# A change to a kernel

A Trainium2 kernel in raw Bass. Each change is traced through the code before it is run; then its result is given, and at the end why.

## The inputs

From the reference program:

~~~python
kernel_name = 'mk_adaln_ffn_d1_seqx_r4_7d5846'
~~~

The reference program's inputs, by name, type and shape:

~~~text
x: float32 [64, 64, 1024]
cond_128: float32 [64, 128]
L0_cond_W0: float32 [128, 128]
L0_cond_b0: float32 [128]
L0_cond_W1: float32 [128, 128]
L0_cond_b1: float32 [128]
L0_cond_W2: float32 [128, 8]
L0_cond_b2: float32 [8]
L0_cond_weight: float32 [8, 64, 64, 1]
L0_cond_bias_k: float32 [8, 64]
L0_ffn_weight: float32 [1024, 1024]
L0_ffn_bias: float32 [1024]
L0_ffn_lora_A: float32 [3, 16, 1024]
L0_ffn_lora_B: float32 [3, 1024, 16]
L0_ffn_lora_start_indices: int32 [4]
~~~

## The kernel

This version passes the check below. Parts that the changes do not touch are left out, as marked.

~~~python
from contextlib import ExitStack
import concourse.bass as bass
from concourse import mybir
BATCH = 64
CHAN = 64
HID = 1024
EMB = 128
NMIX = 8
NLORA = 3
RANK = 16
P = 128
SLOTS = P // CHAN
TILES = BATCH // SLOTS
PAIRS = TILES // 2
KC = HID // P
LR = NLORA * RANK
COLS = HID + LR
HK = KC // 2
HC = COLS // 2
PART = HC // 2
NPART = 2
XC = HK * P
A_AT = HC - LR
B11, B21, T2, T3, T1, B22, T4 = range(7)
NOPS = 7
OPS = ("P1", "P2", "P6", "P7", "P5", "P3", "P4")
LEFT = {"P1": "A11", "P2": "A12", "P6": "S2", "P7": "S3", "P5": "S1", "P3": "S4", "P4": "A22"}
RIGHT = {"P1": B11, "P2": B21, "P6": T2, "P7": T3, "P5": T1, "P3": B22, "P4": T4}
PLACE = {"A11": 0, "S1": 0, "A12": 1, "S4": 1, "S2": 2, "S3": 3, "A22": 4}
NPLACE = 5
PRODS = NPART * len(OPS)
SUMS = ("S1", "S3", "S2", "S4")
PLAIN_PAIRS = 2
FIRST_X = ((0, 0), (1, 0), (0, 1), (1, 1))
FIRST_PLACE = {(0, 0): 0, (0, 1): 1, (1, 1): 2, (1, 0): 3}
PLAIN = [[(i, j, n) for n in order for j in range(2) for i in range(2)] for order in ((0, 1), (1, 0))]
NPLAIN = len(PLAIN[0])
B_BLOCKS = [(0, 0), (1, 0), (0, 1), (1, 1)]
PIECE_KC = 2
PIECES = [(b, c) for b in B_BLOCKS for c in range(0, HK, PIECE_KC)]
QUADS = ("11", "21", "12", "22")
HALF = 512
NH = HID // HALF
HALVES = [slice(h * HALF, (h + 1) * HALF) for h in range(NH)]
WARM = (20, 5, 5, 15)
SR = SLOTS * RANK
GROUPS = 3
SLOT_ROWS = GROUPS * RANK
NCASE = NLORA + 1
MISC = GROUPS * SR
SUM_ROWS = GROUPS
BIAS = MISC + SLOTS * SUM_ROWS
UP_ROWS = BIAS + 2
TM_ROWS = BIAS - MISC
UP_DMAS = SLOTS * 2 + 1
UP_W = LR * HID // P
BIAS_W = HID // P
CASE_W = RANK * HID // P
CONST_PARTS = {"batch_of_row": TILES, "slots": GROUPS * SLOTS, "parity": SLOTS, "batches": BATCH, "low_rows": 1}
REP = P // NMIX
OSET = REP // SLOTS
OG = CHAN // OSET
COND_PARTS = {"cond": BATCH, "w0": P, "w1": P, "w2": NMIX, "b0": 1, "b1": 1}
WN = HID // P
WN_PLACES = 4
def adaln_ffn(nc, x, x_t, cond_pack, b2, mixw, bias_k, wa, up_b, b_rows, w_rows, a_rows, starts, consts, out):
# ... lines 67 to 69 left out
    ALU = mybir.AluOpType
    ACT = mybir.ActivationFunctionType
    AX_X = mybir.AxisListType.X
    up_dram = nc.dram_tensor("up_scratch", [NCASE, GROUPS, RANK * HID], F32, kind="Internal").ap()
    ws_dram = nc.dram_tensor("ws_scratch", [SUM_ROWS, NCASE, HID], F32, kind="Internal").ap()
    tm_dram = nc.dram_tensor("tm_scratch", [TM_ROWS, BATCH, CHAN], F32, kind="Internal").ap()
    mix_dram = nc.dram_tensor("mix_scratch", [TILES, P, CHAN], F32, kind="Internal").ap()
    bias_dram = nc.dram_tensor("bias_scratch", [2, HID], F32, kind="Internal").ap()
    ctx = ExitStack()
    with ctx:
        def sb(name, shape, dt=F32):
            return ctx.enter_context(nc.sbuf_tensor(name, shape, dt))
        def slab(name, size):
            sb(name, [P, size // 4])
            return nc.sbuf_base - size
        def at(name, shape, place, dt=F32):
            return nc.alloc_sbuf_tensor_at(name, shape, dt, offset=place)
        def ps(name, shape):
            return ctx.enter_context(nc.psum_tensor(name, shape, F32))
        def sem(name):
            return ctx.enter_context(nc.semaphore(name))
        wa_hi = sb("wa_hi", [P, NOPS, HK, HC], F32R)
        w_place = slab("w_slab", NOPS * HK * HC * 4)
        wa_lo = at("wa_lo", [P, NOPS, HK, HC], w_place, F32R)
        w_raw = at("w_raw", [P, NOPS, HK, HC], w_place)
        RAW = {(0, 0): T1, (1, 0): T4, (0, 1): T3, (1, 1): T2}
        HI = {(0, 0): B11, (1, 0): B21, (0, 1): T4, (1, 1): B22}
# ... lines 97 to 106 left out
        cond_part, pos = {}, 0
# ... lines 108 to 110 left out
        h1 = at("h1", [P, BATCH], u_place + 1344)
        h2 = at("h2", [P, BATCH], u_place + 1600)
# ... lines 113 to 116 left out
        bias_k_sb = at("bias_k_sb", [NMIX, CHAN], u_place + 3840)
        agg_b_hi = at("agg_b_hi", [BATCH, CHAN], u_place + 4096, F32R)
        agg_b_lo = at("agg_b_lo", [BATCH, CHAN], u_place + 4352)
# ... lines 120 to 148 left out
        b2_sb = sb("b2_sb", [BATCH, NMIX])
# ... lines 150 to 175 left out
        acc_a, acc_x = group_a[:, :, 0:PART], group_x[:, :, 0:PART]
        cond_ps = t_ps
# ... lines 178 to 186 left out
        w_in = [sem(f"w_in{n}") for n in range(len(PIECES))]
        wn_in = [sem(f"wn_in{n}") for n in range(WN_PLACES)]
        cond_in = sem("cond_in")
        b2_in = sem("b2_in")
        mixw_in = sem("mixw_in")
        bias_k_in = sem("bias_k_in")
# ... lines 193 to 213 left out
        h1_ready = sem("h1_ready")
        h2_summed = sem("h2_summed")
        h2_ready = sem("h2_ready")
        logits_summed = sem("logits_summed")
# ... lines 218 to 225 left out
        agg_b_summed = sem("agg_b_summed")
        agg_b_hi_ready = sem("agg_b_hi_ready")
        agg_b_lo_ready = sem("agg_b_lo_ready")
# ... lines 229 to 250 left out
        w_hi_ready = sem("w_hi_ready")
        w_lo_ready = sem("w_lo_ready")
# ... lines 253 to 282 left out
        LAST = PAIRS - 1
        def is_pair(q, n):
            return isinstance(q, int) and q == n
        def all_pairs(engine, body):
            body(PLAIN_PAIRS)
            with engine.Fori(PLAIN_PAIRS + 1, LAST) as q:
                body(q)
            body(LAST)
        def prod_by(q, name, part=NPART - 1):
            return q * PRODS + (OPS.index(name) * NPART + part + 1 - PLAIN_PAIRS * PRODS)
        def sum_by(q, name):
            return q * len(SUMS) + (SUMS.index(name) + 1 - PLAIN_PAIRS * len(SUMS))
        def split_by(q):
            return q - (PLAIN_PAIRS - 1)
        def plain_by(q, i, j, n):
            return q * NPLAIN + PLAIN[q].index((i, j, n)) + 1
        def tile_by(q, i):
            return q * 2 + (2 - i)
        def blk_by(q, i):
            return q * 2 + (i + 1)
        def half_by(q, i, h):
            return q * 4 + (2 * i + h + 1)
        quad_at = {"11": (0, 0), "12": (0, 1), "21": (1, 0), "22": (1, 1)}
        def quad(part, name):
            i, n = quad_at[name]
            return part[:, i, n * HC:(n + 1) * HC].rearrange("p (n c) -> p n c", n=NPART)
        def x_half(i, j):
            return raw[:, i, j * XC:(j + 1) * XC]
        def left_raw(name):
            return {"A11": x_half(0, 0), "A12": x_half(0, 1), "A22": x_half(1, 1), "S1": s1_raw[:],
                    "S3": x_half(1, 0), "S2": x_half(0, 0), "S4": x_half(0, 1)}[name]
        @block.sync
        def _(sp):
            def load_first(q, k):
                i, j = FIRST_X[k]
                sp.dma_start(x_half(i, j), x_t[q][:, i, j * XC:(j + 1) * XC]).then_inc(x_first_in[k], 16)
            def load_w(n):
                (j, half), c = PIECES[n]
                sp.dma_start(w_raw[:, RAW[j, half], c:c + PIECE_KC, :], wa[B_BLOCKS.index((j, half))][:, c:c + PIECE_KC, :]).then_inc(w_in[n], 16)
            def load_wn(n):
                place = n % WN_PLACES
                if n >= WN_PLACES:
                    sp.wait_ge(wn_summed, n - WN_PLACES + 1)
                if n == 0:
                    sp.dma_start(wn_sb[0:LR, 0, :], a_rows).then_inc(wn_in[0], 16)
                else:
                    sp.dma_start(wn_sb[:, place, :], w_rows[n - 1]).then_inc(wn_in[place], 16)
            def load_blk(j, i):
                for b in range(SLOTS):
                    own = slice(b * CHAN, (b + 1) * CHAN)
                    sp.dma_start(blk_f[own, i, own], mix_dram[j][own, :]).then_inc(blk_in[i], 16)
            def case_of(j, slot):
                return sp.value_load(case_i[0:1, bass.ds(j * SLOTS + slot, 1)], min_val=0, max_val=NCASE - 1)
            def fill_ranks(j, i, cases):
                for slot, case in enumerate(cases):
                    sp.dma_start(b_sel[slot * SLOT_ROWS:(slot + 1) * SLOT_ROWS, i, :].bitcast(F32),
                                 up_dram[bass.ds(case, 1), :, :].rearrange("c g (r o) -> (c g r) o", o=HID)).then_inc(up_in[i], 16)
                sp.dma_start(t_parts[MISC:BIAS, i, :].bitcast(F32),
                             tm_dram.rearrange("n b c -> n (b c)")[:, bass.ts(j, P)]).then_inc(up_in[i], 16)
            def fill_sums(i, cases):
                for slot, case in enumerate(cases):
                    lo = MISC + slot * SUM_ROWS
                    sp.dma_start(b_sel[lo:lo + SUM_ROWS, i, :].bitcast(F32),
                                 ws_dram[:, bass.ds(case, 1), :].rearrange("g c o -> (g c) o")).then_inc(up_in[i], 16)
            def load_x(j, i):
                sp.dma_start(xo[:, i, :], x[j]).then_inc(x_in[i], 16)
            def load_raw(q):
                sp.dma_start(x_half(0, 0), x_t[q][:, 0, 0:XC]).then_inc(raw_in, 16)
                sp.dma_start(raw[:, 1, :], x_t[q][:, 1, :]).then_inc(raw_in, 16)
            def load_raw12(q):
                sp.dma_start(x_half(0, 1), x_t[q][:, 0, XC:]).then_inc(raw12_in, 16)
            sp.dma_start(cond_all[:], cond_pack).then_inc(cond_in, 16)
            load_first(0, 0)
            load_w(0)
            load_w(1)
            load_first(0, 1)
            sp.dma_start(b2_sb[:], b2.to_broadcast([BATCH, NMIX])).then_inc(b2_in, 16)
            load_first(0, 2)
            load_first(0, 3)
            load_w(2)
            load_w(3)
            sp.dma_start(bias_k_sb[:], bias_k).then_inc(bias_k_in, 16)
            sp.dma_start(const_all[:], consts).then_inc(const_in, 16)
            sp.dma_start(starts_i[:], starts.to_broadcast([P, NLORA + 1])).then_inc(starts_in, 16)
            sp.dma_start(up_raw[:], up_b).then_inc(up_raw_in, 16)
            load_w(4)
            load_w(5)
            sp.wait_ge(mixw_cleared, 1)
            for b in range(SLOTS):
                sp.dma_start(mixw_sb[b * CHAN:(b + 1) * CHAN, :, b, :], mixw).then_inc(mixw_in, 16)
            load_w(6)
            load_w(7)
            load_wn(0)
            load_wn(1)
            for k in range(len(FIRST_X)):
                sp.wait_ge(x0_lo, k + 1)
                load_first(1, k)
            load_wn(2)
            sp.dma_start(b_cols[:], b_rows).then_inc(b_cols_in, 16)
            sp.wait_ge(up_hi_ready, 1)
            sp.wait_ge(up_lo_ready, 1)
# ... lines 384 to 388 left out
            for n, part in enumerate((up_hi, up_lo)):
                sp.dma_start(bias_dram[n, :].rearrange("(p f) -> p f", p=P), part[:, UP_W:].bitcast(F32)).then_inc(up_out, 16)
            load_wn(3)
            sp.wait_ge(ones_made, 1)
# ... lines 393 to 419 left out
            for g, part in enumerate((ws_hi, ws_hi, ws_lo)):
                sp.dma_start(ws_dram[g, :, :].rearrange("c (b o) -> (c b) o", o=P), part[:].bitcast(F32)).then_inc(ws_out, 16)
            for i in range(2):
                load_x(i, i)
# ... lines 424 to 426 left out
            def store(q, i):
                sp.wait_ge(half_added, half_by(q, i, 1))
                sp.dma_start(out[q * 2 + i], xo[:, i, :]).then_inc(stored[i], 16)
            def reload_blk(q):
                sp.wait_ge(t_mixed, q * 2)
                sp.wait_ge(blk_lo_ready, q * 2)
                for i in range(2):
                    load_blk(q * 2 + i, i)
            def refill(q, i):
                j = q * 2 + i
                cases = [case_of(j, slot) for slot in range(SLOTS)]
                sp.wait_ge(half_done, half_by(q - 1, i, 1))
                fill_ranks(j, i, cases)
                fill_sums(i, cases)
            def reload_x(q, i):
                sp.wait_ge(stored[i], q * 16)
                load_x(q * 2 + i, i)
            def first_tile(q):
                reload_blk(q)
                refill(q, 0)
                store(q - 1, 0)
                reload_x(q, 0)
            def second_tile(q):
                reload_x(q, 1)
                refill(q, 1)
            first_tile(1)
            def body(q):
                store(q - 2, 1)
                if not is_pair(q, LAST):
                    sp.wait_ge(xs_lo_ready["A22"], split_by(q))
                    load_raw(q + 1)
                second_tile(q - 1)
                if not is_pair(q, LAST):
                    sp.wait_ge(xs_lo_ready["S4"], split_by(q))
                    load_raw12(q + 1)
                first_tile(q)
# ... lines 463 to 473 left out
        def _(pool):
# ... lines 475 to 477 left out
            pool.affine_select(out=diag[:], in_=diag[:], compare_op=ALU.is_ge, fill=0.0, base=0,
                               pattern=[[-NMIX, REP]], channel_multiplier=1).then_inc(consts_begun, 1)
            pool.wait_ge(consts_begun, 2)
            pool.affine_select(out=diag[:], in_=diag[:], compare_op=ALU.is_ge, fill=0.0, base=NMIX - 1,
                               pattern=[[NMIX, REP]], channel_multiplier=-1).then_inc(diag_made, 1)
            pool.memset(ident[:], 0.0).then_inc(consts_begun, 1)
            pool.wait_ge(consts_begun, 3)
# ... lines 485 to 488 left out
        @block.scalar
        def _(act):
            def x_first_high(q, k):
                i, j = FIRST_X[k]
                act.wait_ge(x_first_in[k], (q + 1) * 16)
                if q > 0:
                    act.wait_ge(plain_done, max(plain_by(q - 1, i, j, n) for n in range(2)))
                act.activation(xs[:, FIRST_PLACE[i, j], 0, :], x_half(i, j), ACT.Copy).then_inc(x0_hi, 1)
            def w_high(n):
                b, c = PIECES[n]
                act.wait_ge(w_in[n], 16)
                act.activation(wa_hi[:, HI[b], c:c + PIECE_KC, :], w_raw[:, RAW[b], c:c + PIECE_KC, :], ACT.Copy).then_inc(w_hi_ready, 1)
            def t_op_high(k, made):
                act.wait_ge(w_sum_ready, made)
                act.activation(wa_hi[:, k, :, :], w_raw[:, k, :, :], ACT.Copy).then_inc(t_op_hi[k], 1)
            def left_high(q, name, free):
                if name in SUMS:
                    act.wait_ge(s_made, sum_by(q, name))
                elif name == "A12":
                    act.wait_ge(raw12_in, split_by(q) * 16)
                else:
                    act.wait_ge(raw_in, split_by(q) * 32)
                if free is not None:
                    act.wait_ge(prods, prod_by(*free))
                act.activation(xs[:, PLACE[name], 0, :], left_raw(name), ACT.Copy).then_inc(xs_hi_ready[name], 1)
            def left_high_first(name, i, j):
                act.wait_ge(plain_done, max(plain_by(PLAIN_PAIRS - 1, i, j, n) for n in range(2)))
                left_high(PLAIN_PAIRS, name, None)
            def z_high(name, source):
                act.activation(quad(z_hi, name), source, ACT.Copy).then_inc(z_hi_ready[name], 1)
            def copy_p1(q):
                act.wait_ge(prods, prod_by(q, "P1"))
                act.wait_ge(z_lo_ready["12"], q)
                act.wait_ge(p_ready[0], q)
                act.activation(u[:, 0, :, :], acc_a, ACT.Copy).then_inc(p1_copied, 1)
            def z11_high(q):
                act.wait_ge(c11_made, q)
                act.wait_ge(half_done, half_by(q - 1, 0, 1))
                z_high("11", u[:, 1, :, :])
            def z12_high(q):
                act.wait_ge(c12_made, q)
                act.wait_ge(half_done, half_by(q - 1, 0, 1))
                z_high("12", u[:, 0, :, :])
            def z22_high(q):
                act.wait_ge(c22_made, q)
                act.wait_ge(half_done, half_by(q - 1, 1, 1))
                z_high("22", c22_raw[:])
            def z21_high(q):
                act.wait_ge(c21_made, q * NPART)
                act.wait_ge(half_done, half_by(q - 1, 1, 1))
                z_high("21", u[:, 2, :, :])
            def blk_high(q, i):
                if not is_pair(q, 0):
                    act.wait_ge(half_done, half_by(q - 1, i, 1))
                act.wait_ge(blk_in[i], (q + 1) * 16 * SLOTS)
                act.activation(blk_hi[:, i, :], blk_f[:, i, :], ACT.Copy).then_inc(blk_hi_ready, 1)
            def t_high(q, i):
                act.wait_ge(t_mixed, tile_by(q, i))
                act.activation(t_parts[0:MISC, i, :], tile_ps[i][0:MISC, 0:P], ACT.Copy).then_inc(t_hi_ready, 1)
            def evict_mix(n):
                act.wait_ge(mix_summed, n + 1)
                lo = n * 2 * OSET
                act.activation(mix[:, :, lo:lo + 2 * OSET].rearrange("p t o -> p o t"),
                               mix_ps[n][:].rearrange("p (o t) -> p o t", t=TILES), ACT.Copy).then_inc(mix_ready, 1)
            def sum_wn(n):
                place = n % WN_PLACES
                act.wait_ge(wn_in[place], 16 * (n // WN_PLACES + 1))
                if n == 0:
                    act.activation(wn_sb[0:LR, 0, :], wn_sb[0:LR, 0, :], ACT.Copy, accum_out=a_sum[:, 0:1]).then_inc(wn_summed, 1)
                else:
                    act.activation(wn_sb[:, place, :], wn_sb[:, place, :], ACT.Copy, accum_out=ws_col[:, 0, n - 1:n]).then_inc(wn_summed, 1)
            def tm_rows():
                act.wait_ge(const_in, 16)
                act.wait_ge(agg_b_hi_ready, 1)
                act.wait_ge(agg_b_lo_ready, 1)
                for n in range(SLOTS):
                    own, pos = const["parity"][0:BATCH, n:n + 1], n * SUM_ROWS
                    act.activation(tm_sb[:, pos:pos + SUM_ROWS:2, :],
                                   agg_b_hi[:].bitcast(F32).unsqueeze(1).to_broadcast([BATCH, 2, CHAN]),
                                   ACT.Copy, scale=own).then_inc(tm_ready, 1)
                    act.activation(tm_sb[:, pos + 1, :], agg_b_lo[:], ACT.Copy, scale=own).then_inc(tm_ready, 1)
            def plain_high(name, group, done):
                act.wait_ge(plain_done, done)
                z_high(name, group)
            act.wait_ge(warm_ready, 1)
            act.activation(warm[:, 0:1], warm[:, 0:1], ACT.Gelu).then_inc(warmed, 1)
            act.wait_ge(h1_summed, 1)
            act.activation(h1[:], cond_ps[:, 0:BATCH], ACT.Gelu, bias=cond_part["b0"]).then_inc(h1_ready, 1)
            x_first_high(0, 0)
            act.wait_ge(h2_summed, 1)
            act.activation(h2[:], cond_ps[:, BATCH:2 * BATCH], ACT.Gelu, bias=cond_part["b1"]).then_inc(h2_ready, 1)
            w_high(0)
            w_high(1)
            x_first_high(0, 1)
            act.wait_ge(top_ready, 1)
            act.activation(expd[:], logits[:], ACT.Exp, bias=neg_top[:, 0:1],
                           accum_out=exp_sum[:, 0:1]).then_inc(exp_ready, 1)
            x_first_high(0, 2)
            x_first_high(0, 3)
            w_high(2)
            w_high(3)
            act.wait_ge(diag_ready, 1)
            act.activation(att_t[:], cond_ps[0:NMIX, 192:192 + BATCH], ACT.Copy).then_inc(att_t_ready, 1)
            act.wait_ge(up_raw_in, 16)
            act.activation(up_hi[:], up_raw[:], ACT.Copy).then_inc(up_hi_ready, 1)
            w_high(4)
            w_high(5)
            act.wait_ge(agg_b_summed, 1)
            act.activation(agg_b_hi[:], cond_ps[0:BATCH, 0:CHAN], ACT.Copy).then_inc(agg_b_hi_ready, 1)
            plain_high("11", acc_a, plain_by(0, 0, 1, 0))
            w_high(6)
            w_high(7)
            for n in range(3):
                evict_mix(n)
            plain_high("21", acc_x, plain_by(0, 1, 1, 0))
            evict_mix(3)
            for n in range(3):
                sum_wn(n)
            x_first_high(1, 0)
            t_op_high(T1, 1)
            sum_wn(3)
            plain_high("12", acc_a, plain_by(0, 0, 1, 1))
            x_first_high(1, 1)
            x_first_high(1, 2)
            sum_wn(4)
            plain_high("22", acc_x, plain_by(0, 1, 1, 1))
# ... lines 615 to 621 left out
            tm_rows()
            act.wait_ge(plain_done, plain_by(1, 1, 0, 1))
            t_op_high(T3, 2)
            sum_wn(5)
            t_op_high(T4, 4)
            act.wait_ge(tm_out, 16)
            act.wait_ge(plain_done, plain_by(1, 0, 1, 1))
            act.activation(u[:, 0, :, :], acc_a, ACT.Copy).then_inc(c12_made, 1)
            sum_wn(6)
            act.wait_ge(mix_out, 16)
            act.wait_ge(plain_done, plain_by(1, 1, 1, 1))
            act.activation(c22_raw[:], acc_x, ACT.Copy).then_inc(c22_made, 1)
            for n in range(7, WN + 1):
                sum_wn(n)
            left_high_first("A11", 0, 0)
            act.wait_ge(ws_turned, 1)
            act.activation(ws_hi[:], ws_ps, ACT.Copy).then_inc(ws_hi_ready, 1)
            left_high_first("S3", 1, 0)
            act.wait_ge(plain_done, plain_by(1, 0, 1, 0))
            act.activation(u[:, 1, :, :], acc_a, ACT.Copy).then_inc(c11_made, 1)
            left_high_first("A12", 0, 1)
            act.wait_ge(plain_done, plain_by(1, 1, 1, 0))
            for n in range(NPART):
                act.activation(u[:, 2, n, :], acc_x[:, n, :], ACT.Copy).then_inc(c21_made, 1)
            left_high_first("S2", 1, 1)
            z12_high(1)
# ... lines 648 to 685 left out
        def _(dve):
            dve.memset(idle[:], 0.0).then_inc(idle_ready, 1)
            dve.memset(warm[:], 0.0).then_inc(warm_ready, 1)
            def x_first_low(q, k):
                i, j = FIRST_X[k]
                place = FIRST_PLACE[i, j]
                dve.wait_ge(x0_hi, q * len(FIRST_X) + k + 1)
                dve.tensor_tensor(xs[:, place, 1, :], x_half(i, j), xs[:, place, 0, :].bitcast(F32), ALU.subtract).then_inc(x0_lo, 1)
            def w_low(n):
                b, c = PIECES[n]
                part, k = (wa_hi, T3) if b == (0, 1) else (wa_lo, HI[b])
                dve.wait_ge(w_hi_ready, n + 1)
                dve.tensor_tensor(part[:, k, c:c + PIECE_KC, :], w_raw[:, RAW[b], c:c + PIECE_KC, :],
                                  wa_hi[:, HI[b], c:c + PIECE_KC, :].bitcast(F32), ALU.subtract).then_inc(w_lo_ready, 1)
            def w_sum(dst, a, b, before):
                if before:
                    dve.wait_ge(w_sum_ready, before)
                dve.tensor_tensor(w_raw[:, dst, :, :], w_raw[:, a, :, :], w_raw[:, b, :, :], ALU.subtract).then_inc(w_sum_ready, 1)
            def t_op_low(k):
                dve.wait_ge(t_op_hi[k], 1)
                dve.tensor_tensor(wa_lo[:, k, :, :], w_raw[:, k, :, :], wa_hi[:, k, :, :].bitcast(F32), ALU.subtract).then_inc(t_op_lo[k], 1)
            def left_sum(q, name):
                if name == "S1":
# ... lines 709 to 712 left out
                elif name == "S3":
                    dve.wait_ge(s_made, sum_by(q, "S1"))
                    dve.tensor_tensor(x_half(1, 0), x_half(0, 0), x_half(1, 0), ALU.subtract).then_inc(s_made, 1)
                elif name == "S2":
                    dve.wait_ge(s_made, sum_by(q, "S3"))
                    dve.wait_ge(xs_lo_ready["A11"], split_by(q))
                    dve.tensor_tensor(x_half(0, 0), s1_raw[:], x_half(0, 0), ALU.subtract).then_inc(s_made, 1)
                else:
                    dve.wait_ge(s_made, sum_by(q, "S2"))
                    dve.wait_ge(xs_lo_ready["A12"], split_by(q))
                    dve.tensor_tensor(x_half(0, 1), x_half(0, 1), x_half(0, 0), ALU.subtract).then_inc(s_made, 1)
            def left_low(q, name):
                place = PLACE[name]
                dve.wait_ge(xs_hi_ready[name], split_by(q))
                dve.tensor_tensor(xs[:, place, 1, :], left_raw(name), xs[:, place, 0, :].bitcast(F32),
                                  ALU.subtract).then_inc(xs_lo_ready[name], 1)
            def make_c11(q):
                dve.wait_ge(prods, prod_by(q, "P2"))
                dve.wait_ge(p1_copied, split_by(q))
                dve.wait_ge(z_lo_ready["11"], q)
                dve.tensor_tensor(u[:, 1, :, :], acc_x, u[:, 0, :, :], ALU.add).then_inc(c11_made, 1)
            def make_u2(q):
                dve.wait_ge(prods, prod_by(q, "P6"))
                dve.wait_ge(c11_made, q)
                dve.tensor_tensor(u[:, 0, :, :], acc_a, u[:, 0, :, :], ALU.add).then_inc(u2_made, 1)
            def make_u3(q):
                dve.wait_ge(prods, prod_by(q, "P7"))
                dve.wait_ge(u2_made, split_by(q))
                dve.wait_ge(z_lo_ready["21"], q)
                dve.tensor_tensor(u[:, 2, :, :], acc_x, u[:, 0, :, :], ALU.add).then_inc(u3_made, 1)
            def make_u4(q):
                dve.wait_ge(prods, prod_by(q, "P5"))
                dve.wait_ge(u3_made, split_by(q))
                dve.tensor_tensor(u[:, 0, :, :], acc_a, u[:, 0, :, :], ALU.add).then_inc(u4_made, 1)
            def make_c22(q):
                dve.wait_ge(z_lo_ready["22"], q)
                dve.wait_ge(p_ready[1], q)
                dve.tensor_tensor(c22_raw[:], acc_a, u[:, 2, :, :], ALU.add).then_inc(c22_made, 1)
            def make_c12(q):
                dve.wait_ge(prods, prod_by(q, "P3"))
                dve.wait_ge(u4_made, split_by(q))
                dve.tensor_tensor(u[:, 0, :, :], acc_x, u[:, 0, :, :], ALU.add).then_inc(c12_made, 1)
            def make_c21(q, part):
                dve.wait_ge(prods, prod_by(q, "P4", part))
                dve.tensor_tensor(u[:, 2, part, :], acc_a[:, part, :], u[:, 2, part, :], ALU.add).then_inc(c21_made, 1)
            def z_low(q, name, source):
                dve.wait_ge(z_hi_ready[name], q + 1)
                dve.tensor_tensor(quad(z_lo, name), source, quad(z_hi, name).bitcast(F32), ALU.subtract).then_inc(z_lo_ready[name], 1)
            def p_chain(q, i, order, source):
                dve.tensor_tensor(p_own[:], source.rearrange("p (a r) -> p a r", a=NLORA),
                                  row_masks[:, q * 2 + i, :].unsqueeze(2).to_broadcast([P, NLORA, RANK]),
                                  ALU.mult).then_inc(p_owned, 1)
                dve.wait_ge(p_owned, q * 2 + (order + 1))
                dve.reduce_sum(p_sum[:], p_own[:].rearrange("p a r -> p r a"), AX_X).then_inc(p_summed, 1)
                dve.wait_ge(p_summed, q * 2 + (order + 1))
                dve.tensor_tensor(p_sel[:, i, :].rearrange("p (g r) -> p g r", r=RANK),
                                  p_sum[:].unsqueeze(1).to_broadcast([P, GROUPS * SLOTS, RANK]),
                                  const["slots"].unsqueeze(2).to_broadcast([P, GROUPS * SLOTS, RANK]),
                                  ALU.mult).then_inc(p_ready[i], 1)
            def blk_low(q, i):
                dve.wait_ge(blk_hi_ready, blk_by(q, i))
                dve.tensor_tensor(blk_lo[:, i, :], blk_f[:, i, :], blk_hi[:, i, :].bitcast(F32), ALU.subtract).then_inc(blk_lo_ready, 1)
            def t_low(q, i):
                dve.wait_ge(t_hi_ready, tile_by(q, i))
                ranks = t_parts[0:MISC, i, :]
                dve.scalar_tensor_tensor(out=ranks, in0=ranks.bitcast(F32), scalar=const["low_rows"][0:MISC, 0:1],
                                         in1=tile_ps[i][0:MISC, 0:P], op0=ALU.mult, op1=ALU.add).then_inc(t_lo_ready, 1)
            def add_x(q, i, h):
                dve.wait_ge(x_in[i], (q + 1) * 16)
                dve.wait_ge(half_done, half_by(q, i, h))
                dve.tensor_tensor(xo[:, i, HALVES[h]], out_ps[h][:], xo[:, i, HALVES[h]], ALU.add).then_inc(half_added, 1)
            def make_masks():
                dve.wait_ge(starts_in, 16)
                dve.wait_ge(const_in, 16)
                dve.tensor_copy(starts_f[:], starts_i[:]).then_inc(starts_ready, 1)
                dve.wait_ge(starts_ready, 1)
                batch = const["batch_of_row"]
                dve.tensor_scalar(under[:], batch, starts_f[:, 2:3], None, ALU.is_lt).then_inc(bounds_ready, 1)
                dve.tensor_scalar(over[:], batch, starts_f[:, 2:3], None, ALU.is_ge).then_inc(bounds_ready, 1)
                dve.wait_ge(bounds_ready, 2)
                for a, (start, side, bound) in enumerate(((1, ALU.is_ge, under), (3, ALU.is_lt, over), (3, ALU.is_ge, over))):
                    dve.scalar_tensor_tensor(out=row_masks[:, :, a], in0=batch, scalar=starts_f[:, start:start + 1],
                                             in1=bound[:], op0=side, op1=ALU.mult).then_inc(masks_ready, 1)
            def number_cases():
                batch = const["batches"]
                dve.tensor_scalar(case_f[:], batch, starts_f[:, 1:2], None, ALU.is_ge).then_inc(case_summed, 1)
                for n in range(2, NCASE):
                    dve.wait_ge(case_summed, n - 1)
                    dve.scalar_tensor_tensor(out=case_f[:], in0=batch, scalar=starts_f[:, n:n + 1], in1=case_f[:],
                                             op0=ALU.is_ge, op1=ALU.add).then_inc(case_summed, 1)
                dve.wait_ge(case_summed, NLORA)
                dve.tensor_copy(case_i[:], case_f[:]).then_inc(case_ready, 1)
            def sum_cases():
                dve.wait_ge(abc_summed, 1)
                dve.wait_ge(b_cols_in, 16)
                dve.tensor_tensor(b_cols[:], b_cols[:], abc_ps.unsqueeze(1).to_broadcast([P, WN, LR]), ALU.mult).then_inc(b_scaled, 1)
                dve.wait_ge(b_scaled, 1)
                dve.reduce_sum(b_red[:], b_cols[:].rearrange("p n (a r) -> p n a r", a=NLORA), AX_X).then_inc(b_red_ready, 1)
                dve.wait_ge(b_red_ready, 1)
                dve.wait_ge(wn_summed, WN + 1)
                dve.tensor_tensor(ws_col[:, 1:NCASE, :], b_red[:].rearrange("p n a -> p a n"),
                                  ws_col[:, 0:1, :].to_broadcast([P, NLORA, WN]), ALU.add).then_inc(ws_col_ready, 1)
            x_first_low(0, 0)
            w_low(0)
            w_low(1)
            x_first_low(0, 1)
            dve.wait_ge(logits_summed, 1)
            dve.wait_ge(b2_in, 16)
            dve.tensor_tensor(logits[:], cond_ps[0:BATCH, 128:128 + NMIX], b2_sb[:], ALU.add).then_inc(logits_ready, 1)
            dve.wait_ge(logits_ready, 1)
            dve.reduce_max(top[:], logits[:], AX_X).then_inc(soft, 1)
            dve.wait_ge(soft, 1)
            dve.tensor_scalar(neg_top[:], top[:], -1.0, None, ALU.mult).then_inc(top_ready, 1)
            x_first_low(0, 2)
            dve.wait_ge(exp_ready, 1)
            dve.reciprocal(exp_inv[:], exp_sum[:]).then_inc(soft, 1)
            dve.wait_ge(soft, 2)
            dve.tensor_scalar(att_rep[:], expd[:].unsqueeze(1).to_broadcast([BATCH, REP, NMIX]),
                              exp_inv[:, 0:1], None, ALU.mult).then_inc(att_ready, 1)
            x_first_low(0, 3)
            w_low(2)
            w_low(3)
            dve.wait_ge(att_t_summed, 1)
            dve.wait_ge(diag_made, 1)
            for b in range(SLOTS):
                rows, groups = slice(b * CHAN, (b + 1) * CHAN), slice(b * OSET, (b + 1) * OSET)
                own = cond_ps[rows, 192:192 + BATCH].rearrange("p (t b) -> p b t", b=SLOTS)[:, b, :]
                dve.tensor_tensor(att_diag[rows, :, :], own.unsqueeze(1).to_broadcast([CHAN, OSET, TILES]),
                                  diag[rows, groups].unsqueeze(2).to_broadcast([CHAN, OSET, TILES]),
                                  ALU.mult).then_inc(diag_ready, 1)
            dve.wait_ge(up_hi_ready, 1)
            dve.tensor_tensor(up_lo[:], up_raw[:], up_hi[:].bitcast(F32), ALU.subtract).then_inc(up_lo_ready, 1)
            make_masks()
            w_low(4)
            w_low(5)
            w_sum(T1, T3, T1, 0)
            dve.wait_ge(agg_b_hi_ready, 1)
            dve.tensor_tensor(agg_b_lo[:], cond_ps[0:BATCH, 0:CHAN], agg_b_hi[:].bitcast(F32),
                              ALU.subtract).then_inc(agg_b_lo_ready, 1)
            z_low(0, "11", acc_a)
            w_low(6)
            w_low(7)
            z_low(0, "21", acc_x)
            w_sum(T3, T2, T3, 1)
            w_sum(T2, T2, T1, 2)
            x_first_low(1, 0)
            w_sum(T4, T4, T2, 3)
            z_low(0, "12", acc_a)
            dve.wait_ge(masks_ready, NLORA)
            p_chain(0, 0, 0, group_a[:, 1, PART - LR:PART])
            x_first_low(1, 1)
            x_first_low(1, 2)
            z_low(0, "22", acc_x)
            p_chain(0, 1, 1, group_x[:, 1, PART - LR:PART])
# ... lines 867 to 875 left out
            dve.wait_ge(wn_summed, 1)
            dve.tensor_copy(a_rep[:], a_sum[:, 0:1].to_broadcast([LR, P])).then_inc(a_rep_ready, 1)
            t_op_low(T3)
            dve.wait_ge(up_lo_ready, 1)
# ... lines 880 to 885 left out
            dve.wait_ge(ws_hi_ready, 1)
            dve.tensor_tensor(ws_lo[:], ws_ps, ws_hi[:].bitcast(F32), ALU.subtract).then_inc(ws_lo_ready, 1)
            left_low(PLAIN_PAIRS, "S3")
            def p_12(q):
                dve.wait_ge(c12_made, q)
                p_chain(q, 0, 0 if is_pair(q, 1) else 1, u[:, 0, 1, PART - LR:PART])
            def p_22(q):
                dve.wait_ge(c22_made, q)
                p_chain(q, 1, 1 if is_pair(q, 1) else 0, c22_raw[:, 1, PART - LR:PART])
# ... lines 895 to 997 left out
        def _(pe):
            def keep_warm(n):
                for _ in range(n):
                    pe.matmul(spare_ps[:, 0:P], idle[:], idle[:], start=True, stop=True)
            pe.wait_ge(idle_ready, 1)
            keep_warm(WARM[0])
            pe.wait_ge(cond_in, 16)
            pe.matmul(cond_ps[:, 0:BATCH], cond_part["w0"], cond_part["cond"], start=True, stop=True).then_inc(h1_summed, 1)
            keep_warm(WARM[1])
            pe.wait_ge(h1_ready, 1)
            pe.matmul(cond_ps[:, BATCH:2 * BATCH], cond_part["w1"], h1[:], start=True, stop=True).then_inc(h2_summed, 1)
            keep_warm(WARM[2])
            pe.wait_ge(h2_ready, 1)
            pe.matmul(cond_ps[0:BATCH, 128:128 + NMIX], h2[:], cond_part["w2"], start=True, stop=True).then_inc(logits_summed, 1)
            keep_warm(WARM[3])
            def plain(q, n):
                i, j, half = PLAIN[q][n]
                group = (group_a, group_x)[i]
                place = FIRST_PLACE[i, j]
                pe.wait_ge(x0_lo, q * len(FIRST_X) + FIRST_X.index((i, j)) + 1)
                if q == 0 and n in (4, 5):
                    pe.wait_ge(z_lo_ready[("11", "21")[i]], 1)
                elif q == 1 and n in (0, 1):
                    pe.wait_ge(z_lo_ready[("12", "22")[i]], 1)
                    pe.wait_ge(p_ready[i], 1)
                elif q == 1 and n in (4, 5):
                    pe.wait_ge((c12_made, c22_made)[i], 1)
                block_of = (j, half)
                hi = wa_hi[:, HI[block_of], :, :]
                lo = wa_hi[:, T3, :, :] if block_of == (0, 1) else wa_lo[:, HI[block_of], :, :]
                for c in range(HK):
                    if q == 0 and i == 0 and c % PIECE_KC == 0:
                        pe.wait_ge(w_lo_ready, PIECES.index((block_of, c)) + 1)
                    own = slice(c * P, (c + 1) * P)
                    for part in range(NPART):
                        cols = slice(part * PART, (part + 1) * PART)
                        for k, (x_part, w_part) in enumerate(((0, hi), (0, lo), (1, hi))):
                            mm = pe.matmul(group[:, part, 0:PART], xs[:, place, x_part, own], w_part[:, c, cols],
                                           start=(j == 0 and c == 0 and k == 0), stop=(j == 1 and c == HK - 1 and k == 2))
                mm.then_inc(plain_done, 1)
            def product(q, name, part):
                group = group_x if name in ("P2", "P7", "P3") else group_a
                left, op = LEFT[name], RIGHT[name]
# ... lines 1041 to 1049 left out
                elif name == "P1":
                    pe.wait_ge(c21_made, q * NPART + (part + 1 - 2 * NPART))
                elif part == 0:
                    before = {"P2": (c12_made, q - 1), "P6": (p1_copied, split_by(q)), "P7": (c11_made, q),
# ... lines 1054 to 1062 left out
            def products(q, *names):
                for name in names:
                    for part in range(NPART):
                        product(q, name, part)
            def mix_p(q, i):
                pe.wait_ge(p_ready[i], q + 1)
                pe.wait_ge(blk_in[i], (q + 1) * 16 * SLOTS)
                if is_pair(q, 0):
                    pe.wait_ge(agg_b_lo_ready, 1)
                    pe.wait_ge(mix_ready, OG // 2)
                else:
                    pe.wait_ge(t_lo_ready, tile_by(q - 1, i))
                pe.matmul(tile_ps[i][0:MISC, 0:P], p_sel[:, i, :], blk_f[:, i, :], start=True, stop=True).then_inc(t_mixed, 1)
            def mix_z(q, i, h):
                if h == 0:
                    pe.wait_ge(blk_lo_ready, blk_by(q, i))
                    pe.wait_ge(z_lo_ready["11" if i == 0 else "21"], q + 1)
                else:
                    pe.wait_ge(z_lo_ready["12" if i == 0 else "22"], q + 1)
                if not (is_pair(q, 0) and i == 0):
                    pe.wait_ge(half_added, half_by(q, i, h) - 2)
# ... lines 1084 to 1091 left out
                pe.matmul(out_ps[h][:], t_parts[0:UP_ROWS, i, :], b_sel[0:UP_ROWS, i, HALVES[h]],
                          start=False, stop=True).then_inc(half_done, 1)
            def attention():
                pe.wait_ge(ident_made, 1)
                pe.wait_ge(att_ready, 1)
                pe.matmul(cond_ps[:, 192:192 + BATCH], att_rep[:].rearrange("b g k -> b (g k)"), ident[0:BATCH, 0:BATCH],
                          start=True, stop=True).then_inc(att_t_summed, 1)
            def mixing(n):
                if n == 0:
                    pe.wait_ge(mixw_in, 16 * SLOTS)
                    pe.wait_ge(diag_ready, SLOTS)
                if n == 3:
                    pe.wait_ge(mix_ready, 1)
                for k in range(2):
                    cols = slice(k * OSET * TILES, (k + 1) * OSET * TILES)
                    mm = pe.matmul(mix_ps[n][:, cols], mixw_sb[:, 2 * n + k, :, :].rearrange("p b i -> p (b i)"),
                                   att_diag[:].rearrange("p o t -> p (o t)"), start=True, stop=True)
                mm.then_inc(mix_summed, 1)
            def mix_bias():
                pe.wait_ge(bias_k_in, 16)
                pe.wait_ge(att_t_ready, 1)
                pe.matmul(cond_ps[0:BATCH, 0:CHAN], att_t[:], bias_k_sb[:], start=True, stop=True).then_inc(agg_b_summed, 1)
            plain(0, 0)
            attention()
            plain(0, 1)
            plain(0, 2)
            mix_bias()
            for n in range(3):
                mixing(n)
            plain(0, 3)
            mixing(3)
            for n in range(4, NPLAIN):
                plain(0, n)
            plain(1, 0)
            for i in (1, 0):
                mix_p(0, i)
            for n in range(1, 4):
                plain(1, n)
            pe.wait_ge(a_rep_ready, 1)
            pe.matmul(abc_ps, a_rep[:], ident[0:LR, 0:LR], start=True, stop=True).then_inc(abc_summed, 1)
            plain(1, 4)
            plain(1, 5)
            pe.wait_ge(ws_col_ready, 1)
            pe.matmul(ws_ps, ws_col[:].rearrange("p c n -> p (c n)"), ident[:], start=True, stop=True).then_inc(ws_turned, 1)
            plain(1, 6)
            plain(1, 7)
# ... lines 1138 to 1178 left out
def kernel(**inputs):
# ... lines 1180 to 1182 left out
    def layout(a, shape, axes):
        return np.ascontiguousarray(np.transpose(np.reshape(a, shape), axes))
    row = np.arange(P).reshape(P, 1)
    slot_of_row = row // CHAN
    shape_consts = {
# ... lines 1188 to 1190 left out
        "batches": np.tile(np.arange(BATCH), (P, 1)),
# ... lines 1192 to 1216 left out
    args = {name: nc.dram_tensor(f"in_{name}", a.shape, mybir.dt.from_np(a.dtype), kind="ExternalInput").ap()
            for name, a in arrays.items()}
    out = nc.dram_tensor("out", (TILES, P, HID), mybir.dt.float32, kind="ExternalOutput").ap()
# ... lines 1220 to 1223 left out
~~~

## The check

Each version is built for the chip and then run in the instruction-level simulator with its race detector on. The run must end, and the outputs must be finite and agree with the reference within bounds. A version can fail by a data race, a semaphore race, a deadlock, NaN or inf, wrong values, a read of memory that it has not written, or a refusal by the build. The simulator fills memory that was never written with NaN and refuses most reads of bytes that still belong to an earlier tile. The race detector takes semaphore waits and drains, with what follows from them, as order. Queue order serves between TensorE's matmuls and transposes, except in the row-tile case below; on another engine it does not order a compute instruction's write after an earlier compute instruction's read, whatever the distance. It also counts as data races, when nothing orders them, two engines on one PSUM bank and 32-partition quadrant, reads included; two matmuls from different row tiles of one tiling mode into one bank and quadrant; and two Pool instructions in which different Q7 cores both read or both write the same 16 partitions, the cores being counted from each operand's start partition. A wait on an engine's compute instruction covers its earlier compute instructions. Most reads of SBUF or PSUM bytes last written under another tensor's name are refused, padding included.

## Change 1, to the kernel above

~~~diff
--- before.py
+++ after.py
@@ -36,13 +36,12 @@
 PLAIN = [[(i, j, n) for n in order for j in range(2) for i in range(2)] for order in ((0, 1), (1, 0))]
 NPLAIN = len(PLAIN[0])
 B_BLOCKS = [(0, 0), (1, 0), (0, 1), (1, 1)]
-PIECE_KC = 2
-PIECES = [(b, c) for b in B_BLOCKS for c in range(0, HK, PIECE_KC)]
+PIECES = [(b, c, 1 if b == (0, 0) else 2) for b in B_BLOCKS for c in range(0, HK, 1 if b == (0, 0) else 2)]
 QUADS = ("11", "21", "12", "22")
 HALF = 512
 NH = HID // HALF
 HALVES = [slice(h * HALF, (h + 1) * HALF) for h in range(NH)]
-WARM = (20, 5, 5, 15)
+WARM = (28, 24)
 SR = SLOTS * RANK
 GROUPS = 3
 SLOT_ROWS = GROUPS * RANK
@@ -317,8 +316,8 @@
                 i, j = FIRST_X[k]
                 sp.dma_start(x_half(i, j), x_t[q][:, i, j * XC:(j + 1) * XC]).then_inc(x_first_in[k], 16)
             def load_w(n):
-                (j, half), c = PIECES[n]
-                sp.dma_start(w_raw[:, RAW[j, half], c:c + PIECE_KC, :], wa[B_BLOCKS.index((j, half))][:, c:c + PIECE_KC, :]).then_inc(w_in[n], 16)
+                b, c, size = PIECES[n]
+                sp.dma_start(w_raw[:, RAW[b], c:c + size, :], wa[B_BLOCKS.index(b)][:, c:c + size, :]).then_inc(w_in[n], 16)
             def load_wn(n):
                 place = n % WN_PLACES
                 if n >= WN_PLACES:
@@ -351,27 +350,27 @@
                 sp.dma_start(raw[:, 1, :], x_t[q][:, 1, :]).then_inc(raw_in, 16)
             def load_raw12(q):
                 sp.dma_start(x_half(0, 1), x_t[q][:, 0, XC:]).then_inc(raw12_in, 16)
+            load_first(0, 0)
             sp.dma_start(cond_all[:], cond_pack).then_inc(cond_in, 16)
-            load_first(0, 0)
-            load_w(0)
-            load_w(1)
-            load_first(0, 1)
-            sp.dma_start(b2_sb[:], b2.to_broadcast([BATCH, NMIX])).then_inc(b2_in, 16)
-            load_first(0, 2)
-            load_first(0, 3)
             load_w(2)
             load_w(3)
-            sp.dma_start(bias_k_sb[:], bias_k).then_inc(bias_k_in, 16)
+            load_first(0, 1)
+            load_first(0, 2)
+            sp.dma_start(b2_sb[:], b2.to_broadcast([BATCH, NMIX])).then_inc(b2_in, 16)
+            load_w(4)
+            load_w(5)
+            load_first(0, 3)
             sp.dma_start(const_all[:], consts).then_inc(const_in, 16)
             sp.dma_start(starts_i[:], starts.to_broadcast([P, NLORA + 1])).then_inc(starts_in, 16)
+            sp.dma_start(bias_k_sb[:], bias_k).then_inc(bias_k_in, 16)
             sp.dma_start(up_raw[:], up_b).then_inc(up_raw_in, 16)
-            load_w(4)
-            load_w(5)
+            load_w(6)
+            load_w(7)
             sp.wait_ge(mixw_cleared, 1)
             for b in range(SLOTS):
                 sp.dma_start(mixw_sb[b * CHAN:(b + 1) * CHAN, :, b, :], mixw).then_inc(mixw_in, 16)
-            load_w(6)
-            load_w(7)
+            load_w(8)
+            load_w(9)
             load_wn(0)
             load_wn(1)
             for k in range(len(FIRST_X)):
@@ -495,9 +494,9 @@
                     act.wait_ge(plain_done, max(plain_by(q - 1, i, j, n) for n in range(2)))
                 act.activation(xs[:, FIRST_PLACE[i, j], 0, :], x_half(i, j), ACT.Copy).then_inc(x0_hi, 1)
             def w_high(n):
-                b, c = PIECES[n]
+                b, c, size = PIECES[n]
                 act.wait_ge(w_in[n], 16)
-                act.activation(wa_hi[:, HI[b], c:c + PIECE_KC, :], w_raw[:, RAW[b], c:c + PIECE_KC, :], ACT.Copy).then_inc(w_hi_ready, 1)
+                act.activation(wa_hi[:, HI[b], c:c + size, :], w_raw[:, RAW[b], c:c + size, :], ACT.Copy).then_inc(w_hi_ready, 1)
             def t_op_high(k, made):
                 act.wait_ge(w_sum_ready, made)
                 act.activation(wa_hi[:, k, :, :], w_raw[:, k, :, :], ACT.Copy).then_inc(t_op_hi[k], 1)
@@ -570,38 +569,41 @@
             def plain_high(name, group, done):
                 act.wait_ge(plain_done, done)
                 z_high(name, group)
+            for n in range(2):
+                b, c, size = PIECES[n]
+                act.dma_start(w_raw[:, RAW[b], c:c + size, :], wa[B_BLOCKS.index(b)][:, c:c + size, :]).then_inc(w_in[n], 16)
             act.wait_ge(warm_ready, 1)
             act.activation(warm[:, 0:1], warm[:, 0:1], ACT.Gelu).then_inc(warmed, 1)
+            x_first_high(0, 0)
+            w_high(0)
             act.wait_ge(h1_summed, 1)
             act.activation(h1[:], cond_ps[:, 0:BATCH], ACT.Gelu, bias=cond_part["b0"]).then_inc(h1_ready, 1)
-            x_first_high(0, 0)
+            for n in range(1, 4):
+                w_high(n)
+            x_first_high(0, 1)
             act.wait_ge(h2_summed, 1)
             act.activation(h2[:], cond_ps[:, BATCH:2 * BATCH], ACT.Gelu, bias=cond_part["b1"]).then_inc(h2_ready, 1)
-            w_high(0)
-            w_high(1)
-            x_first_high(0, 1)
+            x_first_high(0, 2)
+            w_high(4)
+            w_high(5)
             act.wait_ge(top_ready, 1)
             act.activation(expd[:], logits[:], ACT.Exp, bias=neg_top[:, 0:1],
                            accum_out=exp_sum[:, 0:1]).then_inc(exp_ready, 1)
-            x_first_high(0, 2)
             x_first_high(0, 3)
-            w_high(2)
-            w_high(3)
             act.wait_ge(diag_ready, 1)
             act.activation(att_t[:], cond_ps[0:NMIX, 192:192 + BATCH], ACT.Copy).then_inc(att_t_ready, 1)
             act.wait_ge(up_raw_in, 16)
             act.activation(up_hi[:], up_raw[:], ACT.Copy).then_inc(up_hi_ready, 1)
-            w_high(4)
-            w_high(5)
-            act.wait_ge(agg_b_summed, 1)
-            act.activation(agg_b_hi[:], cond_ps[0:BATCH, 0:CHAN], ACT.Copy).then_inc(agg_b_hi_ready, 1)
             plain_high("11", acc_a, plain_by(0, 0, 1, 0))
             w_high(6)
             w_high(7)
-            for n in range(3):
+            plain_high("21", acc_x, plain_by(0, 1, 1, 0))
+            act.wait_ge(agg_b_summed, 1)
+            act.activation(agg_b_hi[:], cond_ps[0:BATCH, 0:CHAN], ACT.Copy).then_inc(agg_b_hi_ready, 1)
+            w_high(8)
+            w_high(9)
+            for n in range(4):
                 evict_mix(n)
-            plain_high("21", acc_x, plain_by(0, 1, 1, 0))
-            evict_mix(3)
             for n in range(3):
                 sum_wn(n)
             x_first_high(1, 0)
@@ -692,11 +694,11 @@
                 dve.wait_ge(x0_hi, q * len(FIRST_X) + k + 1)
                 dve.tensor_tensor(xs[:, place, 1, :], x_half(i, j), xs[:, place, 0, :].bitcast(F32), ALU.subtract).then_inc(x0_lo, 1)
             def w_low(n):
-                b, c = PIECES[n]
+                b, c, size = PIECES[n]
                 part, k = (wa_hi, T3) if b == (0, 1) else (wa_lo, HI[b])
                 dve.wait_ge(w_hi_ready, n + 1)
-                dve.tensor_tensor(part[:, k, c:c + PIECE_KC, :], w_raw[:, RAW[b], c:c + PIECE_KC, :],
-                                  wa_hi[:, HI[b], c:c + PIECE_KC, :].bitcast(F32), ALU.subtract).then_inc(w_lo_ready, 1)
+                dve.tensor_tensor(part[:, k, c:c + size, :], w_raw[:, RAW[b], c:c + size, :],
+                                  wa_hi[:, HI[b], c:c + size, :].bitcast(F32), ALU.subtract).then_inc(w_lo_ready, 1)
             def w_sum(dst, a, b, before):
                 if before:
                     dve.wait_ge(w_sum_ready, before)
@@ -813,9 +815,11 @@
                 dve.tensor_tensor(ws_col[:, 1:NCASE, :], b_red[:].rearrange("p n a -> p a n"),
                                   ws_col[:, 0:1, :].to_broadcast([P, NLORA, WN]), ALU.add).then_inc(ws_col_ready, 1)
             x_first_low(0, 0)
-            w_low(0)
-            w_low(1)
+            for n in range(4):
+                w_low(n)
             x_first_low(0, 1)
+            x_first_low(0, 2)
+            w_low(4)
             dve.wait_ge(logits_summed, 1)
             dve.wait_ge(b2_in, 16)
             dve.tensor_tensor(logits[:], cond_ps[0:BATCH, 128:128 + NMIX], b2_sb[:], ALU.add).then_inc(logits_ready, 1)
@@ -823,15 +827,13 @@
             dve.reduce_max(top[:], logits[:], AX_X).then_inc(soft, 1)
             dve.wait_ge(soft, 1)
             dve.tensor_scalar(neg_top[:], top[:], -1.0, None, ALU.mult).then_inc(top_ready, 1)
-            x_first_low(0, 2)
+            w_low(5)
             dve.wait_ge(exp_ready, 1)
             dve.reciprocal(exp_inv[:], exp_sum[:]).then_inc(soft, 1)
             dve.wait_ge(soft, 2)
             dve.tensor_scalar(att_rep[:], expd[:].unsqueeze(1).to_broadcast([BATCH, REP, NMIX]),
                               exp_inv[:, 0:1], None, ALU.mult).then_inc(att_ready, 1)
             x_first_low(0, 3)
-            w_low(2)
-            w_low(3)
             dve.wait_ge(att_t_summed, 1)
             dve.wait_ge(diag_made, 1)
             for b in range(SLOTS):
@@ -842,17 +844,17 @@
                                   ALU.mult).then_inc(diag_ready, 1)
             dve.wait_ge(up_hi_ready, 1)
             dve.tensor_tensor(up_lo[:], up_raw[:], up_hi[:].bitcast(F32), ALU.subtract).then_inc(up_lo_ready, 1)
-            make_masks()
-            w_low(4)
-            w_low(5)
-            w_sum(T1, T3, T1, 0)
-            dve.wait_ge(agg_b_hi_ready, 1)
-            dve.tensor_tensor(agg_b_lo[:], cond_ps[0:BATCH, 0:CHAN], agg_b_hi[:].bitcast(F32),
-                              ALU.subtract).then_inc(agg_b_lo_ready, 1)
             z_low(0, "11", acc_a)
             w_low(6)
             w_low(7)
             z_low(0, "21", acc_x)
+            make_masks()
+            dve.wait_ge(agg_b_hi_ready, 1)
+            dve.tensor_tensor(agg_b_lo[:], cond_ps[0:BATCH, 0:CHAN], agg_b_hi[:].bitcast(F32),
+                              ALU.subtract).then_inc(agg_b_lo_ready, 1)
+            w_sum(T1, T3, T1, 0)
+            w_low(8)
+            w_low(9)
             w_sum(T3, T2, T3, 1)
             w_sum(T2, T2, T1, 2)
             x_first_low(1, 0)
@@ -1004,12 +1006,6 @@
             pe.wait_ge(cond_in, 16)
             pe.matmul(cond_ps[:, 0:BATCH], cond_part["w0"], cond_part["cond"], start=True, stop=True).then_inc(h1_summed, 1)
             keep_warm(WARM[1])
-            pe.wait_ge(h1_ready, 1)
-            pe.matmul(cond_ps[:, BATCH:2 * BATCH], cond_part["w1"], h1[:], start=True, stop=True).then_inc(h2_summed, 1)
-            keep_warm(WARM[2])
-            pe.wait_ge(h2_ready, 1)
-            pe.matmul(cond_ps[0:BATCH, 128:128 + NMIX], h2[:], cond_part["w2"], start=True, stop=True).then_inc(logits_summed, 1)
-            keep_warm(WARM[3])
             def plain(q, n):
                 i, j, half = PLAIN[q][n]
                 group = (group_a, group_x)[i]
@@ -1026,8 +1022,9 @@
                 hi = wa_hi[:, HI[block_of], :, :]
                 lo = wa_hi[:, T3, :, :] if block_of == (0, 1) else wa_lo[:, HI[block_of], :, :]
                 for c in range(HK):
-                    if q == 0 and i == 0 and c % PIECE_KC == 0:
-                        pe.wait_ge(w_lo_ready, PIECES.index((block_of, c)) + 1)
+                    for m, (b, first, _) in enumerate(PIECES):
+                        if q == 0 and i == 0 and (b, first) == (block_of, c):
+                            pe.wait_ge(w_lo_ready, m + 1)
                     own = slice(c * P, (c + 1) * P)
                     for part in range(NPART):
                         cols = slice(part * PART, (part + 1) * PART)
@@ -1112,15 +1109,20 @@
                 pe.wait_ge(att_t_ready, 1)
                 pe.matmul(cond_ps[0:BATCH, 0:CHAN], att_t[:], bias_k_sb[:], start=True, stop=True).then_inc(agg_b_summed, 1)
             plain(0, 0)
+            pe.wait_ge(h1_ready, 1)
+            pe.matmul(cond_ps[:, BATCH:2 * BATCH], cond_part["w1"], h1[:], start=True, stop=True).then_inc(h2_summed, 1)
+            plain(0, 1)
+            pe.wait_ge(h2_ready, 1)
+            pe.matmul(cond_ps[0:BATCH, 128:128 + NMIX], h2[:], cond_part["w2"], start=True, stop=True).then_inc(logits_summed, 1)
+            plain(0, 2)
             attention()
-            plain(0, 1)
-            plain(0, 2)
+            plain(0, 3)
             mix_bias()
             for n in range(3):
                 mixing(n)
-            plain(0, 3)
+            plain(0, 4)
             mixing(3)
-            for n in range(4, NPLAIN):
+            for n in range(5, NPLAIN):
                 plain(0, n)
             plain(1, 0)
             for i in (1, 0):
~~~

### Trace

1. Diff in order, facts only.
 - Constants: `PIECES` becomes triples, `PIECE_KC` goes, `WARM` has two entries.
 - SP: `load_w` uses `size`; the first loads are reordered, and `load_w(0)`, `load_w(1)` leave.
 - ACT: two `act.dma_start` into `w_raw` with `w_in[0]`, `w_in[1]`; `w_high`, `x_first_high`, h1, h2, exp, `agg_b_hi`, the "11"/"21" copies and `evict_mix` are reordered.
 - DVE: `w_low` takes `size`; `x_first_low(0, 2)`, the softmax steps, `make_masks`, `agg_b_lo`, `w_sum(T1, ...)` and the z_low calls are reordered.
 - PE: the h2 and logits matmuls move behind `plain(0, 0)` and `plain(0, 1)`; attention, mix_bias and mixing each move one plain later; the `w_lo_ready` wait searches `PIECES`.

2. Piece table, with HK = 4. Block (0,0) gives n = 0..3 at c = 0,1,2,3, size 1. Block (1,0) gives n = 4,5 at c = 0,2; (0,1) gives 6,7; (1,1) gives 8,9, all size 2. `w_in` has `len(PIECES)` = 10 semaphores. ACT loads 0 and 1, SP loads 2 to 9, each once, so every `w_in[n]` reaches exactly 16. The Trainium skill's DMA page allows a plain DMA from the ACT queue, with 16 as full completion. Each slice stays within c < 4. Coverage is complete.

3. Does a PE wait name the wrong piece? `plain(0,0)` has block (0,0): c = 0,1,2,3 waits for 1,2,3,4. `plain(0,2)`, block (1,0), waits 5 at c = 0 and 6 at c = 2. `plain(0,4)` waits 7, 8; `plain(0,6)` waits 9, 10. At c = 1, 3 of the size-2 blocks no piece matches, and the piece waited for at c - 1 covers them. DVE runs `w_low` in order 0..9 with `w_hi_ready >= n + 1`, and ACT runs `w_high` 0..9. For i = 1 no wait is needed because the preceding i = 0 plain on the same block already waited. Counts agree.

4. Could the three engines block each other at the start? PE issues h1, fed by `cond_in`, then `plain(0,0)` needs `x0_lo` 1 and `w_lo_ready` 4. ACT does x_first_high 0, w_high 0, h1 (h1_summed is already issued), w_high 1..3, x_first_high 1, then waits `h2_summed`. DVE does x low 0, w_low 0..3, x low 1. So `plain(0,0)` ends, `h1_ready` holds, and h2 runs. `plain(0,1)` needs `x0_lo` 2, which is there. ACT makes `h2_ready`; the logits matmul runs. ACT then does x high 2, w_high 4, 5. DVE does x low 2, w_low 4, then waits `logits_summed`, which precedes `plain(0,2)` on PE. No cycle so far.

5. `plain(0,2)` needs `w_lo_ready` 6, and `w_low(5)` stands after `top_ready` on DVE, depending only on logits. ACT gets `top_ready`, makes exp, then x high 3. DVE makes `att_ready`; PE `attention()` follows. DVE x low 3 precedes its `att_t_summed` wait, so `plain(0,3)` gets `x0_lo` 4. `diag_ready`, `att_t_ready`, `up_hi_ready` follow in turn. `mix_bias` needs `bias_k_in` (an SP load without a wait before it) and `att_t_ready`. This part completes.

6. Second part. ACT "11" waits `plain_by(0,0,1,0)` = 3, and "21" waits 4. DVE: z_low "11", w_low 6, 7, z_low "21". `plain(0,4)` wants z "11" and pieces 6, 7; it sits behind `mixing(0..2)`, which need `mixw_in` and `diag_ready` 2. Then `mixing(3)` wants `mix_ready` 1. ACT reaches `evict_mix(0)` after `agg_b_summed` (mix_bias, already issued) and w_high 8, 9 (SP loads behind `mixw_cleared`). `evict_mix(3)` needs `mix_summed` 4, from `mixing(3)`, which needs only the first eviction. `plain(0,6)` wants `w_lo_ready` 10; DVE arrives there after `agg_b_hi_ready`, which ACT gives before any mix wait. Every edge points backward.

7. Shared PSUM in `cond_ps`. h2's matmul waits `h1_ready`, so ACT has finished reading; logits waits `h2_ready`; attention waits `att_ready`, after DVE read the logits. DVE reads rows 0..63, increments `diag_ready`, and ACT reads rows 0..7; its second DVE part reads rows 64..127, other quadrants. `mix_bias` writes rows 0..63 after `att_t_ready`. ACT reads them after `agg_b_summed`, DVE after `agg_b_hi_ready`, and `mix_p(0, i)` waits `agg_b_lo_ready`. Each pair on a quadrant has a wait.

8. Accumulation banks. "11" is read from `acc_a` by ACT, then DVE; the next writer `plain(0,4)` waits `z_lo_ready["11"]`. "21" is likewise closed by `plain(0,5)`. The h2 and logits matmuls between plains fall between finished or differently based groups: `cond_ps` is another tensor, and group_a's open sum is not cleared by `start=True` there as long as the tensors have separate banks, which earlier interleaving of attention with plains also required. The allocation lines are left out; attention's old place between `plain(0,0)` and `plain(0,1)` makes the same clearing of `cond_ps` during an open group_a sum.

9. `w_sum` hazards, since DVE queue order does not cover a write after a read. `w_sum(T1, T3, T1, 0)` overwrites raw block (0,0), read by `w_low(0..3)`. DVE has passed `z_hi_ready["21"]`, which follows `plain_done` 4, which follows `w_lo_ready` 6: those reads are done. ACT's reads are covered by `w_hi_ready`. Its T3 operand is block (0,1), pieces 6 and 7, and `w_low(7)` waited `w_hi_ready` 8, so the data has landed. `w_sum(T3, T2, T3, 1)` waits `w_sum_ready` 1, covering w_low 6, 7, and T2 landed because `w_low(9)` waited 10. `w_sum(T2, T2, T1, 2)` waits for `w_sum(T3)`, which covers w_low 8, 9. `wa_lo` places 0, 1, 5 are disjoint from raw 4, 6, 3, 2, although both lie in one slab.

10. Moved SBUF reads. `cond_all` is 330 floats = 1320 bytes, below h1 at 1344; w1 and w2 are now read later, and the printed writers of `u` come only at `c12_made`, long after. `bias_k_sb` ends at 3840 + 256 = 4096, where `agg_b_hi` begins. Next pair's `load_first(1, k)` still waits `x0_lo >= k + 1` in FIRST_X order. `make_masks` still precedes `p_chain`, with `const_in` and `starts_in` waits intact.

11. What about mixing(0..2) now following `plain(0,3)` while "21" no longer trails the evictions on ACT? If `mixw_sb` or a mix bank shared bytes with z "21", this would race. Already `mixing(3)`, reading `att_diag` and `mixw_sb[:, 6:8]`, ran unordered with "21", and mixing 0..2 unordered with "11". The placements of `mixw_sb` and `mix_ps` are left out, so the remainder rests on unseen lines; no printed line shows an overlap.

12. Weighing: no cycle, miscounted wait or unordered pair emerges. The riskiest access is `w_sum(T1, ...)` overwriting raw weights after the moved `w_low` calls, closed by `dve.wait_ge(z_hi_ready[name], q + 1)` through `plain_done` and `w_lo_ready`. The forecast is a pass, with remaining doubt on hidden overlays.

Verdict before the run: it passes the check (chance of passing: 82 in 100).

### Result

The version passed the check. It also gave the right result on a Trainium2 chip.

## Why change 1 passed

A near version deadlocked:

~~~text
DeadlockException: Deadlock detected!
simulate(): machine quiescent with 29 timeline(s) still parked — deadlock:
  core 0 I-1185: parked on SemWait { wait: SyncWait { sync_type: semaphore, id: 163, ant_name: Some("agg_b_hi_ready"), wait_mode: sem_ge_imm, wait_value: Some(1), wait_reg: None }, receive_overhead_ns: 7 }
  core 0 I-127: parked on SemWait { wait: SyncWait { sync_type: semaphore, id: 172, ant_name: Some("mix_ready"), wait_mode: sem_ge_imm, wait_value: Some(4), wait_reg: None }, receive_overhead_ns: 0 }
[cut]
~~~

From that version to this one:

~~~diff
--- before.py
+++ after.py
@@ -595,15 +595,14 @@
             act.wait_ge(up_raw_in, 16)
             act.activation(up_hi[:], up_raw[:], ACT.Copy).then_inc(up_hi_ready, 1)
+            plain_high("11", acc_a, plain_by(0, 0, 1, 0))
             w_high(6)
             w_high(7)
+            plain_high("21", acc_x, plain_by(0, 1, 1, 0))
             act.wait_ge(agg_b_summed, 1)
             act.activation(agg_b_hi[:], cond_ps[0:BATCH, 0:CHAN], ACT.Copy).then_inc(agg_b_hi_ready, 1)
-            plain_high("11", acc_a, plain_by(0, 0, 1, 0))
             w_high(8)
             w_high(9)
-            for n in range(3):
+            for n in range(4):
                 evict_mix(n)
-            plain_high("21", acc_x, plain_by(0, 1, 1, 0))
-            evict_mix(3)
             for n in range(3):
                 sum_wn(n)
@@ -846,15 +845,15 @@
             dve.wait_ge(up_hi_ready, 1)
             dve.tensor_tensor(up_lo[:], up_raw[:], up_hi[:].bitcast(F32), ALU.subtract).then_inc(up_lo_ready, 1)
-            make_masks()
+            z_low(0, "11", acc_a)
             w_low(6)
             w_low(7)
-            w_sum(T1, T3, T1, 0)
+            z_low(0, "21", acc_x)
+            make_masks()
             dve.wait_ge(agg_b_hi_ready, 1)
             dve.tensor_tensor(agg_b_lo[:], cond_ps[0:BATCH, 0:CHAN], agg_b_hi[:].bitcast(F32),
                               ALU.subtract).then_inc(agg_b_lo_ready, 1)
-            z_low(0, "11", acc_a)
+            w_sum(T1, T3, T1, 0)
             w_low(8)
             w_low(9)
-            z_low(0, "21", acc_x)
             w_sum(T3, T2, T3, 1)
             w_sum(T2, T2, T1, 2)
@@ -1117,13 +1116,12 @@
             pe.matmul(cond_ps[0:BATCH, 128:128 + NMIX], h2[:], cond_part["w2"], start=True, stop=True).then_inc(logits_summed, 1)
             plain(0, 2)
+            attention()
             plain(0, 3)
-            attention()
-            plain(0, 4)
             mix_bias()
             for n in range(3):
                 mixing(n)
-            plain(0, 5)
+            plain(0, 4)
             mixing(3)
-            for n in range(6, NPLAIN):
+            for n in range(5, NPLAIN):
                 plain(0, n)
             plain(1, 0)
~~~

The fragile place is the order of `mix_bias()`, `plain(0, 4)` and the "11" copy. `plain(0, 4)` waits `z_lo_ready["11"]`, which needs `z_high` "11" on the scalar engine and `z_low` "11" on the vector engine.

In the near version, both stood behind agg_b work. The scalar engine waited `agg_b_summed` before `plain_high("11", ...)`, and the vector engine waited `agg_b_hi_ready` before `z_low(0, "11", acc_a)`. Only `mix_bias()` raises `agg_b_summed`, and on the PE it came after `plain(0, 4)`. That closes a cycle.

The message fits. I-1185, likely the vector wait, is parked on `agg_b_hi_ready` at 1. I-127, parked on `mix_ready` at 4, is likely a reader of the mix evictions, which never begin because `evict_mix` follows the blocked wait. Its instruction is not printed.

The passing version issues `mix_bias()` before `plain(0, 4)` and puts both "11" halves, hi and lo, before the agg_b waits. `mix_bias()` then needs only `bias_k_in` and `att_t_ready`, so `agg_b_summed` no longer depends on "11". The deciding rule comes from the code: waits in one engine's stream hold back everything behind them, so no wait may depend on a later instruction of the chain. The old kernel was safe because `mix_bias()` came before `plain(0, 4)`.

The trace in hindsight. The forecast was right. Step 6 decided it: it puts `mix_bias` ahead of `plain(0,4)` and the "11" halves ahead of the agg_b waits. Steps 4 and 5 hold for the start.

Step 1 is false in "attention, mix_bias and mixing each move one plain later": attention moves from after `plain(0, 0)` to after `plain(0, 2)`, two plains; the others move one. Step 8 gives its old place correctly.

The remaining counts hold on recount, among them the ten pieces, waits 7, 8 and 10, and 330 floats or 1320 bytes. Step 12 names `w_sum(T1, ...)` as riskiest, while the near run shows the agg_b cycle was.

Steps 8 and 11 rested partly on left-out allocations; the simulator pass settles those doubts for the checker, and the chip gave the right result.

To carry over. When matmuls are moved past one another in a kernel with in-order streams, list for each moved one the waits of the instruction now before it, and follow each back through the other engines to see that none sits behind a wait on the moved matmul.
